# A change to a kernel

A Trainium2 kernel in Tile. Each change is traced through the code before it is run; then its result is given, and at the end why.

## The inputs

The reference program's inputs, by name, type and shape:

~~~text
x: float32 [64, 64, 256]
cond_1024: float32 [64, 256]
L0_cond_conv_b: float32 [256]
L0_cond_Wp: float32 [256, 128]
L0_cond_bp: float32 [128]
L0_cond_Ws: float32 [256, 64]
L0_cond_bs: float32 [64]
L0_cond_A_log: float32 [64]
L0_cond_dt_log: float32 [64]
L0_cond_Wo: float32 [64, 256]
L0_cond_bo: float32 [256]
L0_attn_query_proj: float32 [16, 16, 256]
L0_attn_key_proj: float32 [16, 16, 256]
L0_attn_value_proj: float32 [16, 64, 256]
L0_attn_output_proj: float32 [256, 16, 64]
L0_cond2_weight: float32 [256, 256]
L0_ffn_norm1_w: float32 [256]
L0_ffn_w1: float32 [1024, 256]
L0_ffn_act_scale: float32 [1]
L0_ffn_act_bias: float32 [1]
L0_ffn_norm2_w: float32 [1024]
L0_ffn_w2: float32 [256, 1024]
L1_cond_Wx: float32 [256, 256]
L1_cond_Wh: float32 [256, 256]
L1_cond_b: float32 [256]
L1_attn_W_in: float32 [256, 1024]
L1_attn_W_conv: float32 [512, 1, 4]
L1_attn_b_conv: float32 [512]
L1_attn_W_xproj: float32 [512, 48]
L1_attn_W_dt: float32 [16, 512]
L1_attn_b_dt: float32 [512]
L1_attn_A_log: float32 [512, 16]
L1_attn_D: float32 [512]
L1_attn_W_out: float32 [512, 256]
L1_cond2_W_router: float32 [8, 512]
L1_cond2_router_bias: float32 [8]
L1_cond2_s_w1: float32 [2, 512, 256]
L1_cond2_s_w3: float32 [2, 512, 256]
L1_cond2_s_w2: float32 [2, 256, 512]
L1_cond2_r_w1: float32 [8, 256, 256]
L1_cond2_r_w2: float32 [8, 256, 256]
L1_ffn_Wg: float32 [8, 256]
L1_ffn_W1: float32 [8, 704, 256]
L1_ffn_W2: float32 [8, 704, 256]
L1_ffn_W3: float32 [8, 256, 704]
~~~

## The kernel

This version passes the check below. Parts that the changes do not touch are left out, as marked.

~~~python
import math
from collections import deque
from contextlib import ExitStack
from itertools import chain, cycle, islice, repeat
from types import SimpleNamespace
import concourse.bass as bass
import concourse.tile as tile
from concourse import mybir
from concourse.bass import ts
from concourse.masks import make_identity
from concourse._compat import with_exitstack
F32 = mybir.dt.float32
# ... lines 13 to 16 left out
AX = mybir.AxisListType
PSUM = bass.MemoryType.PSUM
P = 128
B, L, D = 64, 64, 256
NT = B * L
CH = 512
NCH = NT // CH
KD = D // P
CB = CH // L
NTT = NT // P
EPS = 1e-8
MAGIC = 12582912.0
def setup(ctx, tc, a):
    nc = tc.nc
    g = SimpleNamespace(nc=nc, tc=tc, a=a)
    const = ctx.enter_context(tc.tile_pool(name="const", bufs=1))
# ... lines 33 to 36 left out
    g.ones = const.tile([P, 1], F32, name="one")
    nc.vector.memset(g.ones, 1.0)
    g.condT = const.tile([P, KD, B], F32, name="condT")
    nc.sync.dma_start(g.condT, a["condT"].rearrange("(k p) b -> p k b", p=P))
# ... lines 41 to 46 left out
def banks(g):
    stack = ExitStack()
    g.psum, g.tag = stack.enter_context(g.tc.tile_pool(name="psum", bufs=4, space=PSUM)), None
    return stack.close
def bank(g, shape=(P, CH), dt=F32, tag="ps"):
    tag = g.tag or tag
    return g.psum.tile(list(shape), dt, tag=tag, name=tag)
def column(ap):
    return ap.unsqueeze(1)
def softplus(nc, z, t1, t2):
    nc.scalar.activation(t1, z, AF.Abs)
    nc.scalar.activation(t1, t1, AF.Exp, scale=-1.0)
    nc.vector.tensor_scalar(t2, t1, 1.0, None, ALU.add)
    nc.vector.scalar_tensor_tensor(t1, t2, 1.0, t1, ALU.subtract, ALU.subtract)
# ... lines 61 to 63 left out
def rsqrt(nc, v, r, t):
    nc.scalar.activation(r, v, AF.Sqrt)
    nc.vector.reciprocal(r, r)
    nc.vector.tensor_mul(t, r, r)
    nc.vector.tensor_mul(t, t, v)
    nc.vector.tensor_scalar(t, t, -0.5, 1.5, ALU.mult, ALU.add)
    nc.vector.tensor_mul(r, r, t)
# ... lines 71 to 91 left out
def conditioned_scan(g, keep, loads, between):
    nc, tc, a = g.nc, g.tc, g.a
    N = a["Ws"].shape[1]
    HB = B // 2
    cs = keep.tile([P, HB, L], F32, name="cs")
    with tc.tile_pool(name="cv", bufs=1) as cvp:
        cv = cvp.tile([P, B, P], F32, name="cv")
        with tc.tile_pool(name="toeplitz", bufs=1) as tp:
            T = tp.tile([P, L, P], F32, name="T")
            xl = tp.tile([P, B, P], F32, name="xl")
# ... lines 102 to 109 left out
            for i in range(P // 8):
                ps = bank(g, (P, 8, B), tag=("ps", "acc")[i % 2])
# ... lines 112 to 119 left out
        with tc.tile_pool(name="scan", bufs=1) as sp, tc.tile_pool(name="conv", bufs=2) as cp2:
# ... lines 121 to 126 left out
            nc.vector.tensor_scalar(small[:, 1:2], small[:, 0:1], -1.0, 1.0, ALU.mult, ALU.add)
# ... lines 128 to 130 left out
            for c in range(NCH // 2):
                chunks = (c, c + NCH // 2)
                convs = []
                for h in range(2):
                    conv = cp2.tile([P, KD, CB, L], F32, name=f"conv{h}")
                    for q in range(2):
                        ps = bank(g, (P, 4, KD, L), tag="acc")
                        for j in range(4):
                            nc.tensor.transpose(ps[:, j], cv[:, chunks[h] * CB + q * 4 + j, :], g.ident)
                        nc.scalar.activation(
                            conv[:, 0, ts(q, 4), :], ps[:, :, 0, :], AF.Identity, bias=w.conv_b[:, 0:1]
# ... lines 142 to 146 left out
                for i, (lhs, rhs) in enumerate(((w.Wp[:, :, 0:N], convs), (w.Wp[:, :, N : 2 * N], convs), (w.Ws, xs))):
                    ps = bank(g)
# ... lines 149 to 154 left out
                    f = AF.Tanh if i == 1 else AF.Identity
                    nc.scalar.activation(flat(t), ps, f, bias=w.col[:, i : i + 1])
# ... lines 157 to 161 left out
                nc.vector.scalar_tensor_tensor(flat(sB), flat(sB), dt, flat(sU), ALU.mult, ALU.mult)
                nc.vector.tensor_tensor_scan(flat(t1), flat(dec), flat(sB), 0.0, ALU.mult, ALU.add)
                nc.vector.tensor_mul(cs[:, ts(c, CB), :], t1, sC)
    return cs
def attention_loads(g, pool, raw):
    nc, a = g.nc, g.a
    w = SimpleNamespace()
    w.H, w.K, w.V = 16, 16, 64
    HK, HV = w.H * w.K, w.H * w.V
    w.raw = raw.tile([P, KD, 2 * HK + HV], F32, name="Wraw")
    for src, n0 in ((a["WqT"], 0), (a["WkT"], HK), (a["WvT"], 2 * HK)):
# ... lines 173 to 181 left out
def attention_weights(g, pool, raw, w):
    nc, a = g.nc, g.a
    HK, HV = w.H * w.K, w.H * w.V
    w.Wqkv = pool.tile([P, 2 * HK], F32, name="Wqk")
    w.Wv = pool.tile([P, HV // P, L], F32, name="Wv")
    nb = 2 * HK // P
    w.b = pool.tile([P, nb + HV // P], F32, name="bqkv")
    w.bqk, w.bv = w.b[:, :nb].rearrange("p (a b) -> p a b", a=2), w.b[:, nb:]
    W, Wo, bo = w.raw, w.Wo, w.bo
    ps = bank(g)
# ... lines 192 to 194 left out
    ps = bank(g)
    for k in range(KD):
        nc.tensor.matmul(ps, Wo[:, k, :], W[:, k, : 2 * HK], start=(k == 0), stop=(k == KD - 1))
    evict(nc, 0, w.Wqkv, ps)
    ps = bank(g, (P, HV // P, L))
    for i in range(HV // P):
        for k in range(KD):
            nc.tensor.matmul(ps[:, i, :], W[:, k, 2 * HK + i * P : 2 * HK + (i + 1) * P], Wo[:, k, :L], start=(k == 0), stop=(k == KD - 1))
    evict(nc, 1, w.Wv, ps)
    ps = bank(g)
    for i in range(W.shape[2] // P):
        for k in range(KD):
            nc.tensor.matmul(ps[:, i : i + 1], W[:, k, ts(i, P)], bo[:, k : k + 1], start=(k == 0), stop=(k == KD - 1))
    nc.vector.tensor_copy(w.b, ps[:, : W.shape[2] // P])
    some = raw.tile([P, KD + 1], F32, name="some")
    nc.vector.tensor_scalar(some[:, :KD], bo, 0.0, None, ALU.not_equal)
    nc.vector.tensor_reduce(some[:, KD:], some[:, :KD], AX.X, ALU.add)
    ps = bank(g)
    nc.tensor.matmul(ps[0:1, 0:1], some[:, KD:], g.ones, start=True, stop=True)
    w.any = pool.tile([1, 1], I32, name="any")
    nc.vector.tensor_copy(w.any, ps[0:1, 0:1])
    m8 = pool.tile([P, 8], F32, name="mask8")
    nc.gpsimd.memset(m8, 1.0 / math.sqrt(w.K))
    nc.gpsimd.affine_select(
        out=m8, in_=m8, compare_op=ALU.is_ge, fill=0.0, base=0, pattern=[[-w.K, 8]], channel_multiplier=1
    )
    nc.gpsimd.affine_select(
        out=m8, in_=m8, compare_op=ALU.is_ge, fill=0.0, base=w.K - 1, pattern=[[w.K, 8]], channel_multiplier=-1
    )
    w.mask = pool.tile([P, 4], F32, name="mask")
    for r in range(2):
        nc.vector.tensor_copy(w.mask[ts(r, L), :], m8[ts(r, L), ts(r, 4)])
    w.bq = pool.tile([P, HK // P, 4], F32, name="bq")
    for i in range(HK // P):
        nc.vector.tensor_scalar(w.bq[:, i, :], w.mask, w.bqk[:, 0, i : i + 1], None, ALU.mult)
    return w
def value_weights(g, w, v, out, scale=1.0):
    nc = g.nc
    for i in range(0, w.H // 2, 2):
        ps = bank(g, (P, 2, D), tag="acc")
        for j in range(2):
            for r in range(2):
# ... lines 237 to 264 stand in the diff
    UT = CH // 2
    UB = CB // 2
    NU = NT // CH
    xh = g.xT.rearrange("p k (h t) -> p k h t", h=2)
    half = lambda i: slice(i * L, (i + 1) * L)
    with (
# ... lines 271 to 302 stand in the diff
            ps = [bank(g, (P, 2, 4, L)) for _ in range(2)]
            for hg in range(2):
                for r in range(2):
                    for j in range(2):
                        b = i * 2 + j
                        nc.tensor.matmul(
                            ps[r][half(j), hg], v.k[half(r), hg, h, ts(b, L)], v.q[half(r), hg, h, b], start=True, stop=True
                        )
            for r in range(2):
                m = mx.rearrange("p (hg r i) -> p r hg i", r=2, i=4)[:, r]
                nc.vector.tensor_reduce(m, ps[r], AX.X, ALU.max)
                nc.vector.tensor_tensor(
                    E.rearrange("p (hg r i) n -> p r hg i n", r=2, i=4)[:, r],
                    ps[r],
                    m.unsqueeze(3).to_broadcast([P, 2, 4, L]),
                    ALU.subtract,
                )
            nc.scalar.activation(E, E, AF.Exp)
            z = p2.tile([P, H], F32, name="z")
            nc.vector.tensor_reduce(z, E, AX.X, ALU.add)
            nc.vector.reciprocal(z, z)
            nc.gpsimd.tensor_mul(E, E, z.unsqueeze(2).to_broadcast([P, H, L]))
            return E
        def values(u, v, h, i, E):
            ps = [bank(g, (P, H // 2, L), tag="acc") for _ in range(2)]
            Er = E.rearrange("p (o r) n -> p r o n", r=2)
            s = keys(u, i)
            for r in range(2):
                for j in range(2):
                    nc.tensor.matmul(ps[j][half(r)], s[half(j), half(h)], Er[half(j), r], start=True, stop=True)
            for j in range(2):
                nc.scalar.copy(v.o[:, :, h, ts(i * 2 + j, L)], ps[j])
        def project_out(u, v):
            for k in range(KD):
                ps = bank(g, (P, 2, UT), tag="acc")
                for o in range(H // 2):
                    nc.tensor.matmul(ps, M[:, o, ts(k, P)], v.o[:, o], start=(o == 0), stop=(o == H // 2 - 1))
                x = xh[:, k, :, ts(u, UT)]
                nc.vector.tensor_add(x, x, ps)
        late = []
        def follow():
            u, v, h, i, E = late.pop(0)
# ... lines 345 to 361 stand in the diff
    nc, a = g.nc, g.a
    w = SimpleNamespace()
    w.F = a["ffn0_w1T"].shape[1]
    w.Wc = pool.tile([P, KD, D], F32, name="Wc")
    nc.sync.dma_start(w.Wc, a["cond2_w"].rearrange("(k p) n -> p k n", p=P))
    w.w1 = pool.tile([P, KD, w.F], F32, name="w1")
    nc.sync.dma_start(w.w1, a["ffn0_w1T"].rearrange("(k p) n -> p k n", p=P))
    w.w2 = pool.tile([P, w.F // P, D], F32, name="w2")
    nc.sync.dma_start(w.w2, a["ffn0_w2T"].rearrange("(k p) n -> p k n", p=P))
    w.n1 = pool.tile([P, D], F32, name="n1")
    nc.sync.dma_start(w.n1, a["norm1_w"].partition_broadcast(P))
    w.n2 = pool.tile([P, w.F], F32, name="n2")
    nc.sync.dma_start(w.n2, a["norm2_w"].partition_broadcast(P))
    w.act = pool.tile([P, 2], F32, name="act")
    nc.sync.dma_start(w.act[:, 0:1], a["act_scale"].partition_broadcast(P))
    nc.sync.dma_start(w.act[:, 1:2], a["act_bias"].partition_broadcast(P))
    return w
def ternary(g, pool, w, ones, name):
    nc = g.nc
# ... lines 381 to 395 stand in the diff
    NF = F // P
    T = 2
    TP = T * P
    NP = NT // TP
    BP = TP // L
    with (
        tc.tile_pool(name="f1", bufs=1) as p1,
# ... lines 403 to 427 stand in the diff
                junk = p1.tile([P, n], BF16, name=f"junk{n}")
                nc.scalar.activation(junk, x[:, t, :], AF.Square, accum_out=ss[:, t : t + 1])
            return ss
        def quantized(x, ss, wn, mean, n):
            st = p3.tile([P, 7, T], F32, name=f"st{n}")
            v, rs, t, most, am, sc, back = (st[:, i, :] for i in range(7))
            nc.gpsimd.tensor_scalar(v, ss, 1.0 / n, EPS, ALU.mult, ALU.add)
            nc.scalar.activation(rs, v, AF.Sqrt)
            nc.vector.reciprocal(rs, rs)
            nc.gpsimd.tensor_mul(t, rs, rs)
            nc.gpsimd.tensor_mul(t, t, v)
            nc.gpsimd.tensor_scalar(t, t, -0.5, 1.5, ALU.mult, ALU.add)
            nc.gpsimd.tensor_mul(rs, rs, t)
            nc.gpsimd.tensor_scalar(most, rs, 127.0 / 1e-5, None, ALU.mult)
            nc.vector.tensor_tensor(x, x, wn.unsqueeze(1).to_broadcast([P, T, n]), ALU.mult)
            nc.vector.tensor_reduce(am, x, AX.X, ALU.max, apply_absolute_value=True)
            nc.vector.reciprocal(sc, am)
            nc.vector.scalar_tensor_tensor(sc, sc, 127.0, most, ALU.mult, ALU.min)
            nc.gpsimd.tensor_mul(back, am, rs)
            nc.gpsimd.tensor_scalar(back, back, 1e-5, mean, ALU.max, ALU.mult)
            q = p2.tile([P, T, n], BF16, name=f"q{n}")
            for i in range(T):
                nc.vector.tensor_scalar(x[:, i, :], x[:, i, :], sc[:, i : i + 1], MAGIC, ALU.mult, ALU.add)
            nc.vector.tensor_scalar(q, x, MAGIC, 127.0, ALU.subtract, ALU.min)
            return q, back
        def product(p, v):
            tok = ts(p, TP)
            xs = p2.tile([P, KD, BP, L], F32, name="xs")
            nc.gpsimd.tensor_tensor(
                xs,
                g.xT[:, :, tok].rearrange("p k (b l) -> p k b l", l=L),
                ys[:, :, ts(p, BP)].unsqueeze(3).to_broadcast([P, KD, BP, L]),
                ALU.mult,
# ... lines 461 to 463 left out
            for t in range(T):
                ps = bank(g, (P, 2, D))
                for k in range(KD):
                    nc.tensor.matmul(ps[:, 0, :], xs2[:, k, ts(t, P)], w.Wc[:, k, :], start=(k == 0), stop=(k == KD - 1))
                for j in range(2):
                    b = p * BP + 2 * t + j
                    nc.tensor.matmul(ps[ts(j, L), 1, :], g.ident[:B, b : b + 1].to_broadcast([B, L]), d, start=True, stop=True)
# ... lines 471 to 474 left out
        def quantize_in(p, v):
            v.q1, v.back1 = quantized(v.gm, v.ss1, w.n1, m1, D)
        def turn(p, v):
            pt = bank(g, (P, KD, TP), BF16)
# ... lines 479 to 483 left out
        def up(p, v):
            v.h = p3.tile([P, T, F], F32, name="h")
            for t in range(T):
                for f in range(F // CH):
                    ps = bank(g)
                    for k in range(KD):
                        nc.tensor.matmul(ps, v.qT[:, k, ts(t, P)], w1q[:, k, ts(f, CH)], start=(k == 0), stop=(k == KD - 1))
                    nc.scalar.activation(v.h[:, t, ts(f, CH)], ps, AF.Relu, scale=v.back1[:, t : t + 1])
                h = v.h[:, t, :]
                nc.scalar.activation(h, h, AF.Square)
                nc.vector.tensor_scalar(h, h, w.act[:, 0:1], w.act[:, 1:2], ALU.mult, ALU.add)
            v.ss = square_sums(v.h, F)
        def quantize(p, v):
            v.q2, v.back2 = quantized(v.h, v.ss, w.n2, m2, F)
        def turn_back(p, v):
            v.q2T = p2.tile([P, T, NF, P], BF16, name="q2T")
            for t in range(T):
                pt = bank(g, (P, NF, P), BF16, tag="acc")
# ... lines 502 to 504 left out
        def down(p, v):
            po = bank(g, (P, KD, TP), tag="acc")
            for t in range(T):
                ps = bank(g, tag="acc")
                for f in range(NF):
                    nc.tensor.matmul(ps[:, :D], v.q2T[:, t, f, :], w2q[:, f, :], start=(f == 0), stop=(f == NF - 1))
                o = p2.tile([P, D], F32, name="o")
                nc.scalar.activation(o, ps[:, :D], AF.Copy, scale=v.back2[:, t : t + 1])
# ... lines 513 to 518 left out
        pairs = [SimpleNamespace() for _ in range(NP)]
# ... lines 520 to 534 left out
def rnn(g, w, hs):
    nc = g.nc
    xv = g.xT.rearrange("p k (b t) -> p k b t", t=L)
    TB = CH // B
    def ahead(t0, ps):
        for o in range(KD):
            for half in range(2):
                for k in range(KD):
                    nc.tensor.matmul(
                        ps[o].rearrange("p t b -> p b t")[:, ts(half, B // 2), :],
                        w.Wx[:, k, ts(o, P)],
                        xv[:, k, ts(half, B // 2), t0 : t0 + TB],
                        start=(k == 0 and half == 0),
# ... lines 548 to 551 left out
    banks_ = lambda: [bank(g, (P, TB, B), tag=("ps", "acc")[o]) for o in range(KD)]
    now = banks_()
    for _ in ahead(0, now):
        pass
    for t0 in range(0, L, TB):
        after = banks_()
        pieces = ahead(t0 + TB, after) if t0 + TB < L else iter(())
        for t in range(t0, t0 + TB):
            for k in range(KD):
                prev = hs[:, k, :, t - 1] if t else g.condT[:, k, :]
                for o in range(KD):
                    nc.tensor.matmul(
                        now[o][:, t - t0, :],
# ... lines 565 to 570 left out
            for o in range(KD):
                nc.scalar.activation(hs[:, o, :, t], now[o][:, t - t0, :], AF.Tanh, bias=w.b[:, o : o + 1])
            next(pieces, None)
        now = after
# ... lines 575 to 577 left out
    w.I = a["m_xproj"].shape[0]
    w.S = a["m_A_log"].shape[1]
# ... lines 580 to 598 left out
def mamba(g, w, hs, beside):
    nc, tc = g.nc, g.tc
    NI, S, R = w.NI, w.S, w.R
    W = R + 2 * S
# ... lines 603 to 605 left out
    PI = 2
# ... lines 607 to 611 left out
    nc.vector.tensor_scalar(w.A, w.A, -1.0, None, ALU.mult)
    hs2 = hs.rearrange("p k b t -> p k (b t)")
    seq = lambda t: t.rearrange("p (b l) -> p b l", l=L)
    with (
        tc.tile_pool(name="m1", bufs=1) as p1,
        tc.tile_pool(name="m2", bufs=2) as p2,
        tc.tile_pool(name="m3", bufs=3) as p3,
        tc.tile_pool(name="m5", bufs=5) as p5,
        tc.tile_pool(name="mps", bufs=1, space=PSUM) as pp,
    ):
        tags = cycle(("mp", "yp0", "yp1", "cb"))
        one = lambda: pp.tile([P, CH], F32, tag=next(tags), name="mp")
# ... lines 624 to 627 left out
        rows = 2 * 32 + S
        parts = [p1.tile([rows, CH], BF16, name=f"parts{i}") for i in range(2)]
        for t in parts:
            nc.gpsimd.memset(t, 0.0)
        unit = p1.tile([P, 2], F32, name="unit")
        for i in range(2):
            nc.gpsimd.memset(unit[:, i : i + 1], 1.0 - 2.0 * i)
        pick = p1.tile([rows, S], BF16, name="pick")
# ... lines 636 to 639 left out
        def head(c, v):
# ... lines 641 to 643 left out
            v.dbc = p2.tile([W, CH], F32, name="dbc")
            v.parts = parts[c % 2]
            for i in range(NI):
                ps = one()
# ... lines 648 to 652 left out
                nc.scalar.activation(acc, ps, AF.Identity, bias=w.col[:, 0, i : i + 1], scale=w.taps[:, i, 3:4])
                for s in range(1, 4):
                    to = seq(acc)[:, :, s:]
                    nc.vector.scalar_tensor_tensor(
                        to, seq(ps)[:, :, : L - s], w.taps[:, i, 3 - s : 4 - s], to, ALU.mult, ALU.add
# ... lines 658 to 661 left out
            ps = one()
            for i in range(NI):
                nc.tensor.matmul(ps[:W, :], w.Wxp[:, i, :], v.xc[:, i, :], start=(i == 0), stop=(i == NI - 1))
                if i < NI - 1:
                    yield MID
            nc.scalar.copy(v.dbc, ps[:W, :])
            v.B = tc.dram_tile((S, CH), F32, name=f"B{c}")
            nc.sync.dma_start(v.B, v.dbc[R : R + S, :])
            r = slice(C0, W)
# ... lines 671 to 675 left out
            for i0 in range(0, NI, PI):
# ... lines 677 to 679 left out
                t2 = p1.tile([P, PI, CH], F32, name="t2")
                for i in range(PI):
                    ps = one()
                    nc.tensor.matmul(ps, w.Wdt[:, ts(i0 + i, P)], v.dbc[:R, :], start=True, stop=True)
                    nc.scalar.activation(z[:, i, :], ps, AF.Relu, bias=w.col[:, 1, i0 + i : i0 + i + 1])
                    nc.scalar.activation(u[:, i, :], ps, AF.Abs, bias=w.col[:, 1, i0 + i : i0 + i + 1])
                    yield
                nc.scalar.activation(u, u, AF.Exp, scale=-1.0)
                nc.scalar.activation(t2, u, AF.Identity, bias=unit[:, 0:1])
                for i in range(PI):
                    ps = one()
                    nc.scalar.activation(ps, t2[:, i, :], AF.Identity, bias=unit[:, 1:2])
# ... lines 692 to 698 left out
        def gates(c, v, i0):
            sz = p2.tile([P, PI, CH], F32, name="sz")
            v.sz.append(sz)
            for i in range(PI):
                ps = one()
# ... lines 704 to 712 left out
        def spread_b(v, n):
            t = p2.tile([P, NB, CH], F32, name="Bn")
            nc.sync.dma_start(t, v.B[n : n + NB, :].partition_broadcast(P))
            return t
        def spread_c(v, n):
            t = pp.tile([P, CH], F32, name="cb")
            nc.tensor.matmul(t, pick[:, n : n + 1].to_broadcast([rows, P]), v.parts, start=True, stop=True)
            return t
        def finish(c, v, i0, yT):
            for i in range(PI):
                ps = one()
# ... lines 724 to 726 left out
                nc.vector.scalar_tensor_tensor(y, y, w.col[:, 2, i0 + i : i0 + i + 1], ps, ALU.mult, ALU.add)
                nc.gpsimd.tensor_mul(y, y, v.sz[i0 // PI][:, i, :])
                yield
        def project(c, v):
            nonlocal others
            x = p2.tile([P, KD, CH], F32, name="x")
            nc.sync.dma_start(x, g.x[:, :, ts(c, CH)])
            to = x if c + 1 < NCH else hs2[:, :, :CH]
            yield
            for k in range(KD):
                ps = one()
                for i in range(NI):
                    nc.tensor.matmul(ps, w.Wout[:, i, ts(k, P)], v.xc[:, i, :], start=(i == 0), stop=(i == NI - 1))
                    if i % 2 and i < NI - 1:
                        yield MID
                nc.vector.tensor_add(to[:, k, :], x[:, k, :], ps)
                yield
            nc.sync.dma_start(g.x[:, :, ts(c, CH)], to)
            if c + 1 < NCH:
                for _ in others:
                    pass
                others = beside(c, x)
        vs = [SimpleNamespace() for _ in range(NCH)]
        hbs, decays = {}, {}
        Bn = None
        def inputs(s):
# ... lines 753 to 758 left out
            nc.gpsimd.tensor_mul(hb, vs[c].dx[p], Bn[:, n % NB, :].unsqueeze(1).to_broadcast([P, PI, CH]))
        def decay(s):
# ... lines 761 to 763 left out
            for i in range(PI):
                nc.scalar.activation(
# ... lines 766 to 768 left out
                    scale=w.A[:, p * PI + i, n : n + 1],
                )
        for _ in head(0, vs[0]):
            pass
        tags = repeat("mp")
        AHEAD = 2
# ... lines 775 to 779 left out
        urgent, pieces, others = iter(()), iter(()), iter(())
        mid = None
        for s in range(LAST):
            c, j = divmod(s, STEPS)
            p, n = divmod(j, S)
            now = vs[c]
            if j == 0:
                ahead = head(c + 1, vs[c + 1]) if c + 1 < NCH else iter(())
                pieces = chain(pieces, gates(c, now, 0), islice(ahead, 2 * NI + 1), gates(c, now, PI), ahead)
# ... lines 789 to 834 left out
        for _ in chain(urgent, others):
# ... lines 836 to 844 left out
def top2_masks(g, pool, sel, rank, n, first_rank):
    nc = g.nc
    first = pool.tile([P, n, NE], F32, name="first")
# ... lines 848 to 877 left out
        rows = NE * chunks * CH
# ... lines 879 to 883 left out
def packed(g):
    nc, tc, a = g.nc, g.tc, g.a
    H = a["moe_r1"].shape[1] // NE
# ... lines 887 to 914 left out
class Routing:
# ... lines 916 to 924 left out
        self.before = tile([P, P], BF16, "before")
        self.ones = tile([P, P], BF16, "onesb")
# ... lines 927 to 946 left out
        self.row = tile([P, 2, self.ntt], mybir.dt.int32, "row")
# ... lines 948 to 954 left out
        both = work.tile([P, n, NE], BF16, name="both")
# ... lines 956 to 967 left out
        ps = bank(self.g, (P, n, NE))
        nc.tensor.matmul(ps, self.before, both, start=True, stop=False)
        nc.tensor.matmul(ps, self.ones, front, start=False, stop=True)
        at = work.tile([P, n, NE], F32, name="at")
# ... lines 972 to 1000 left out
    def read(self, out, row, n, sent=None):
# ... lines 1002 to 1019 left out
        for at, n, rows, lo, hi, row in parts:
# ... lines 1021 to 1046 left out
    def counts(self, work):
        nc = self.g.nc
        ps = bank(self.g, (P, NE))
        total = work.tile([P, NE], BF16, name="total")
        nc.vector.tensor_copy(total, self.seen)
        nc.tensor.matmul(ps, self.ones, total, start=True, stop=True)
        n = work.tile([P, NE], F32, name="n_e")
        nc.vector.tensor_copy(n, ps)
        first = work.tile([P, NE], F32, name="first_t")
        nc.gpsimd.iota(first, [[self.reg, NE]], base=0, channel_multiplier=0, allow_small_or_imprecise_dtypes=True)
        return n, first
    def ends(self, work, count, name):
        nc = self.g.nc
        one = work.tile([P, NE], F32, name=f"one{name}")
# ... lines 1061 to 1065 left out
    def early(self, pool):
# ... lines 1067 to 1069 left out
        with self.g.tc.tile_pool(name=f"{self.name}_table0", bufs=1) as work:
            n, first = self.counts(work)
# ... lines 1072 to 1083 left out
    def tiles(self, pool):
        nc = self.g.nc
        ntl = self.ntl - (EARLY if self.taken is not None else 0)
        out = self.tables(pool, ntl + NHT, "tiles")
        with self.g.tc.tile_pool(name=f"{self.name}_table", bufs=1) as work:
# ... lines 1089 to 1091 left out
            unit = work.tile([P, NE, 2, nk], F32, name="unit")
# ... lines 1093 to 1106 left out
            first = col("first_h")
# ... lines 1108 to 1113 left out
def scores(g, work, W, x, bias=None, one=False):
    nc = g.nc
    ps = bank(g)
# ... lines 1117 to 1132 left out
class Experts:
    def __init__(self, g, pools, packed):
        self.g, self.packed = g, packed
        self.p2, self.p3, self.py, self.pw = pools
    def run(self, sections):
# ... lines 1138 to 1153 left out
        def turn(v):
            S = v.S
# ... lines 1156 to 1165 left out
            at = self.p2.tile([P, TR // P], F32, name="at")[:, :S]
# ... lines 1167 to 1191 left out
        tiles = order()
# ... lines 1193 to 1197 left out
        for _ in range(self.AHEAD):
# ... lines 1199 to 1201 left out
        while ahead:
            yield TILE
            now = ahead.popleft()
# ... lines 1205 to 1211 left out
def in_order(tc, ap, engines, most):
    ins, values = tc.nc.values_load_multi_w_load_instructions(
        ap,
        engines=engines,
        min_val=0,
        max_val=most,
# ... lines 1218 to 1222 left out
class Gelu(Experts):
    AHEAD = 4
    def weights(self, v, w):
        self.H = H = self.g.a["moe_r1"].shape[1] // NE
        v.w1 = w[:, : KD * H].rearrange("p (k n) -> p k n", k=KD)
        v.w2 = w[:, KD * H :].rearrange("p (k d) -> p k d", d=D)
    def up(self, v):
        nc = self.g.nc
        n = self.H // P
        ps = bank(self.g, (P, n, TR))[:, :, : v.rows]
        for j in range(n):
            for k in range(KD):
                nc.tensor.matmul(ps[:, j, :], v.w1[:, k, ts(j, P)], v.xT[:, k, :], start=(k == 0), stop=(k == KD - 1))
# ... lines 1236 to 1238 left out
    def parts(self, v, s):
        return [(v.h[:, j, ts(s, P)], v.w2[:, j, :]) for j in range(self.H // P)]
class Swiglu(Experts):
    AHEAD = 2
# ... lines 1243 to 1248 left out
    def up(self, v):
# ... lines 1250 to 1252 left out
        for i in range(full + 1):
            ps = bank(g, (P, 2, TR))[:, :, : v.rows]
# ... lines 1255 to 1277 left out
class Mixture:
    SENDS = {4: (0,), 5: (1,), 6: (2, 3)}
    def __init__(self, g, pool, shared, x):
# ... lines 1281 to 1293 left out
        ps = bank(g)
        for k in range(KD):
            nc.tensor.matmul(ps[:NE, :B], self.Wr[:, KD + k, :], g.condT[:, k, :], start=(k == 0), stop=(k == KD - 1))
        self.cond = pool.tile([NE, B], F32, name="rcond")
        nc.vector.tensor_copy(self.cond, ps[:NE, :B])
# ... lines 1299 to 1301 left out
    def beside(self, c, x, work):
        g = self.g
        pt = yield from scores(g, work, self.Wr[:, :KD, :], x, self.cond[:, ts(c, CB)], one=True)
# ... lines 1305 to 1314 left out
    def choose(self, i, work):
# ... lines 1316 to 1321 left out
        nc.vector.tensor_tensor(sel, s, self.rb.unsqueeze(1).to_broadcast([P, n, NE]), ALU.add)
# ... lines 1323 to 1325 left out
        two = work.tile([P, n, 2], F32, name="two")
        for j in range(2):
            mine = work.tile([P, n, NE], F32, name="mine")
            nc.vector.tensor_mul(mine, s, masks[j])
            nc.vector.tensor_reduce(two[:, :, j], mine, AX.X, ALU.add)
        den = work.tile([P, n], F32, name="den")
        big = work.tile([P, n], F32, name="big")
        nc.vector.tensor_add(den, two[:, :, 0], two[:, :, 1])
        nc.gpsimd.tensor_scalar(big, den, 1e-9, 0.25, ALU.is_gt, ALU.mult)
        nc.gpsimd.tensor_scalar(den, den, 1e-9, None, ALU.add)
        nc.vector.reciprocal(den, den)
        nc.vector.tensor_mul(den, den, big)
        nc.gpsimd.tensor_scalar(big, big, -0.5, 0.125, ALU.mult, ALU.add)
        wide = lambda t: t.unsqueeze(2).to_broadcast([P, n, 2])
        nc.vector.tensor_tensor(two, two, wide(den), ALU.mult)
        nc.vector.tensor_tensor(tags[:, :, WT - D : WT - D + 2], two, wide(big), ALU.add)
        yield
    def send(self, c, work, pool, x=None):
# ... lines 1344 to 1348 left out
        rows = pool.tile([P, TT, RW], F32, name="rows")
        nc.gpsimd.tensor_copy(rows[:, :, D:], self.tags[:, ts(c, TT), :])
        for half in range(2):
            ps = bank(g, (P, 2, D))
            for t in range(2):
                for k in range(KD):
                    nc.tensor.transpose(ps[:, t, ts(k, P)], x[:, k, ts(half * 2 + t, P)], g.ident)
            nc.scalar.copy(rows[:, ts(half, 2), :D], ps)
            yield
        yield from self.routings[c // MLOT].send(c, rows)
    def shared(self, c, x, work):
        g, nc = self.g, self.g.nc
        NS = self.s1.shape[2] // P
        UT = CH // 2
        for u in range(2):
            xu = x[:, :, ts(u, UT)]
            h = work.tile([P, NS, UT], F32, name="sh")
            for w in (self.s1, self.s3):
                for i in range(NS):
                    if i % 2 == 0:
                        ps = bank(g, (P, 2, UT))
                    for k in range(KD):
                        nc.tensor.matmul(ps[:, i % 2, :], w[:, k, ts(i, P)], xu[:, k, :], start=(k == 0), stop=(k == KD - 1))
                    if i % 2:
# ... lines 1373 to 1375 left out
                        else:
                            up = work.tile([P, 2, UT], F32, name="up")
# ... lines 1378 to 1383 left out
            ps = bank(g, (P, 2, D))
# ... lines 1385 to 1391 left out
            to = self.made[c * CH + u * UT : c * CH + (u + 1) * UT, :]
# ... lines 1393 to 1409 left out
class Gate:
# ... lines 1411 to 1417 left out
        self.rows = {}
    LOT = 2
    def chunk(self, c, rows, work, work2):
        g, nc = self.g, self.g.nc
        x = work2.tile([P, KD, CH], F32, name="x2T")
        for k in range(KD):
            ps = bank(g)
# ... lines 1425 to 1430 left out
        self.rows[c] = rows
# ... lines 1432 to 1434 left out
    def lot(self, i, work):
# ... lines 1436 to 1442 left out
        for j in range(2):
            mine = work.tile([P, n, NE], F32, name="mine")
            nc.vector.tensor_mul(mine, s, masks[j])
            nc.vector.tensor_reduce(tags[:, :, WT - D + j], mine, AX.X, ALU.add)
# ... lines 1447 to 1451 left out
def mixtures(g, mix, x, weights, out, last, work, close):
    nc, tc = g.nc, g.tc
    some = lambda pieces, n: deque(islice(pieces, n), 0)
    def tiles_on(tiles, n, *beside):
        at = 0
        for mark in tiles:
# ... lines 1458 to 1461 left out
            for pieces, many in beside:
                some(pieces, int(at * many) - int((at - 1) * many))
    with ExitStack() as ctx:
        pool = lambda name, bufs: ctx.enter_context(tc.tile_pool(name=name, bufs=bufs))
        p1 = pool("e1", 1)
        gate = Gate(g, p1, x)
        first, q2, q3, qy = pool("qw", Gelu.AHEAD + 1), pool("q2", 2), pool("q3", 2), pool("qy", 6)
# ... lines 1469 to 1471 left out
        tiles = Gelu(g, (q2, q3, qy, first), weights[0]).run(
# ... lines 1473 to 1476 left out
        others, shared = mix.rest(last, work, q3), mix.shared(NCH - 1, last, work)
        for _ in range(5):
            some(others, 1)
            some(shared, 3)
        tiles_on(tiles, n - Gelu.AHEAD + 1, (others, 0.6), (shared, 0.8))
        some(others, None)
        some(shared, None)
        tables1.append(moe1.tiles(p1))
        close()
        pw, p2, p3, py = pool("gw", Swiglu.AHEAD + 1), pool("g2", 2), pool("g3", 3), pool("gy", 4)
        pg, close_pg = scoped(tc, "gate", side="right")
        pg2, close_pg2 = scoped(tc, "gate2", side="right", bufs=2)
# ... lines 1489 to 1514 left out
        some(others, None)
        tables2.append(routing.early(p1))
        next(tiles2)
        some(tiles, None)
        others = gates(range(MLOT, NCH))
        some(tiles2, 7)
        tiles_on(tiles2, EARLY - Swiglu.AHEAD, (others, 1))
        some(others, None)
        close_pg2()
        close_pg()
        tables2.append(routing.tiles(p1))
        px, close_px = scoped(tc, "gx", side="right")
# ... lines 1527 to 1532 left out
        some(tiles2, None)
        for c in range(NCH):
# ... lines 1535 to 1537 left out
            for k in range(KD):
                po = bank(g, tag="acc")
# ... lines 1540 to 1552 left out
        close_px()
def scoped(tc, name, side=None, bufs=1):
    stack = ExitStack()
    kw = {"side": side} if side else {}
    return stack.enter_context(tc.tile_pool(name=name, bufs=bufs, **kw)), stack.close
@with_exitstack
def tile_adaln_attn_ffn_d2(ctx: ExitStack, tc: tile.TileContext, a: dict, out: bass.AP):
    g = setup(ctx, tc, a)
    close_banks = banks(g)
    p_fill, close_fill = scoped(tc, "fill")
    p_x, close_x = scoped(tc, "x")
    p_mid, close_mid = scoped(tc, "w_mid")
    p_attn, close_attn = scoped(tc, "w_attn")
    p_raw, close_raw = scoped(tc, "w_raw", side="right")
    w_attn = None
    def loads():
        nonlocal w_attn
        w_scan = scan_weights(g, p_attn)
        w_attn = attention_loads(g, p_attn, p_raw)
        residual(g, p_x)
        g.nc.sync.dma_start(w_attn.Wout, a["WoutT"].rearrange("(k p) n -> p k n", p=P))
        return w_scan
    def fold():
        attention_weights(g, p_attn, p_raw, w_attn)
        close_raw()
    cs = conditioned_scan(g, p_attn, loads, fold)
    w_ffn0 = ffn0_weights(g, p_mid)
# ... lines 1580 to 1588 stand in the diff
    w_mamba = mamba_weights(g, p_mamba)
    p_hs, close_hs = scoped(tc, "hs", side="right")
    hs = p_hs.tile([P, KD, B, L], F32, name="hs")
    rnn(g, w_rnn, hs)
    close_mid()
    close_x()
    mix = Mixture(g, p_mix, p_shared, rows)
    close_banks()
    work, close_work = scoped(tc, "beside", side="right")
    last = mamba(g, w_mamba, hs, lambda c, x: mix.beside(c, x, work))
    close_banks = banks(g)
    def close():
        for one in (close_work, close_hs, close_mamba, close_shared):
            one()
    mixtures(g, mix, rows["ffn1"], weights, out, last, work, close)
    close_banks()
    close_mix()
    close_fill()
def layout(np, i):
    def T(v):
        return np.swapaxes(v, -1, -2)
    x, cond = i["x"], i["cond_1024"]
    pad = np.zeros((L - 1, D), cond.dtype)
    m = {
        "xT": x.reshape(NT, D).T,
        "x_back": x[:, ::-1].transpose(1, 0, 2),
        "cond_pad": np.concatenate([pad, cond[::-1]]),
        "condT": cond.T,
# ... lines 1617 to 1654 left out
def kernel(**inputs):
# ... lines 1656 to 1669 left out
    return _np.ascontiguousarray(r.results[0]["out_dram"].T).reshape(B, L, D)
~~~

## The check

Each version is built for the chip and then run in the instruction-level simulator with its race detector on. The run must end, and the outputs must be finite and agree with the reference within bounds. A version can fail by a data race, a semaphore race, a deadlock, NaN or inf, wrong values, a read of memory that it has not written, or a refusal by the build. The simulator fills memory that was never written with NaN and refuses most reads of bytes that still belong to an earlier tile. Tile gives a tile its slot at its first write; tiles of one tag take their slots in the order in which the code first writes them, while other ready work may be reordered; a deadlock over slots is found when the kernel is built.

## Change 1, to the kernel above

~~~diff
--- before.py
+++ after.py
@@ -237,28 +237,28 @@
                 rows = slice(r * L, (r + 1) * L)
                 nc.tensor.matmul(ps[rows, j, :], v(i + j, rows), w.Wout[rows, i + j, :], start=True, stop=True)
         nc.vector.tensor_scalar(out[:, i : i + 2, :], ps, scale, None, ALU.mult)
-def attention(g, wa, cs):
+def attention(g, wa, cs, beside):
     nc, tc = g.nc, g.tc
+    cs2 = cs.rearrange("p b l -> p (b l)")
+    (some,) = nc.values_load_multi_w_load_instructions(wa.any, min_val=0, max_val=D)[1]
+    with tc.If(some > 0), tc.tile_pool(name="bias", bufs=1) as kp:
+        ones = kp.tile([P, P], F32, name="ones")
+        nc.vector.memset(ones, 1.0)
+        c = kp.tile([P, wa.H // 2, D], F32, name="c")
+        bv = lambda i, r: wa.bv[r, i : i + 1].to_broadcast([L, L])
+        attend(g, wa, cs2, lambda u, i: ones, c, iter([lambda: value_weights(g, wa, bv, c, 1.0 / L)]), [])
     with tc.tile_pool(name="keys", bufs=1) as kp:
         M = kp.tile([P, wa.H // 2, D], F32, name="M")
         rows = kp.tile([P, NT // CH, 2, P], F32, name="keys")
-        cs2 = cs.rearrange("p b l -> p (b l)")
-        def before():
-            value_weights(g, wa, lambda i, r: wa.Wv[r, i, :], M)
+        def keys():
             for i in range(NT // CH // 2):
                 ps = bank(g, (P, 2, 2, P), tag="acc")
                 for j in range(4):
                     nc.tensor.transpose(ps[:, j // 2, j % 2], cs2[:, ts(i * 4 + j, P)], g.ident)
                 evict(nc, 1, rows[:, ts(i, 2)], ps)
-        attend(g, wa, cs2, lambda u, i: rows[:, u, i], M, before)
-        for v in nc.values_load_multi_w_load_instructions(wa.any, min_val=0, max_val=D)[1]:
-            with tc.If(v > 0):
-                ones = kp.tile([P, P], F32, name="ones")
-                nc.vector.memset(ones, 1.0)
-                c = kp.tile([P, wa.H // 2, D], F32, name="c")
-                bv = lambda i, r: wa.bv[r, i : i + 1].to_broadcast([L, L])
-                attend(g, wa, cs2, lambda u, i: ones, c, lambda: value_weights(g, wa, bv, c, 1.0 / L))
-def attend(g, wa, cs2, keys, M, before):
+        first = (lambda: value_weights(g, wa, lambda i, r: wa.Wv[r, i, :], M), keys)
+        attend(g, wa, cs2, lambda u, i: rows[:, u, i], M, chain(first, beside[0]), beside[1])
+def attend(g, wa, cs2, keys, M, beside, last):
     nc, tc = g.nc, g.tc
     H = wa.H
     HK = H * wa.K
@@ -271,32 +271,31 @@
         tc.tile_pool(name="at2", bufs=2) as p2,
         tc.tile_pool(name="at3", bufs=3) as p3,
     ):
-        def project_in(u):
+        def unit():
             v = SimpleNamespace()
             v.q = p2.tile([P, 2, 2, UB, 4, L], F32, name="q")
             v.k = p2.tile([P, 2, 2, UT], F32, name="k")
             v.o = p2.tile([P, H // 2, 2, UT], F32, name="oT")
-            for i in range(2):
-                ps = [bank(g, (P, 2, UT)) for _ in range(2)]
+            return v
+        def project(u, v, i):
+            ps = [bank(g, (P, 2, UT)) for _ in range(2)]
+            for hg in range(2):
+                for h in range(2):
+                    W = wa.Wqkv[half(h), i * HK + hg * P : i * HK + (hg + 1) * P]
+                    nc.tensor.matmul(ps[h][:, hg, :], W, cs2[half(h), ts(u, UT)], start=True, stop=True)
+            for h in range(2):
                 for hg in range(2):
-                    for h in range(2):
-                        W = wa.Wqkv[half(h), i * HK + hg * P : i * HK + (hg + 1) * P]
-                        nc.tensor.matmul(ps[h][:, hg, :], W, cs2[half(h), ts(u, UT)], start=True, stop=True)
-                for h in range(2):
-                    for hg in range(2):
-                        if i:
-                            b = wa.bqk[:, 1, hg : hg + 1]
-                            nc.scalar.activation(v.k[:, hg, h, :], ps[h][:, hg, :], AF.Identity, bias=b)
-                        else:
-                            for j in range(4):
-                                nc.scalar.activation(
-                                    v.q[:, hg, h, :, j, :],
-                                    ps[h][:, hg, :].rearrange("p (b l) -> p b l", l=L),
-                                    AF.Identity,
-                                    bias=wa.bq[:, hg, j : j + 1],
-                                    scale=wa.mask[:, j : j + 1],
-                                )
-            return v
+                    if i:
+                        nc.scalar.activation(v.k[:, hg, h, :], ps[h][:, hg, :], AF.Identity, bias=wa.bqk[:, 1, hg : hg + 1])
+                        continue
+                    for j in range(4):
+                        nc.scalar.activation(
+                            v.q[:, hg, h, :, j, :],
+                            ps[h][:, hg, :].rearrange("p (b l) -> p b l", l=L),
+                            AF.Identity,
+                            bias=wa.bq[:, hg, j : j + 1],
+                            scale=wa.mask[:, j : j + 1],
+                        )
         def scores(v, h, i):
             E = p3.tile([P, H, L], F32, name="E")
             mx = p2.tile([P, H], F32, name="mx")
@@ -345,17 +344,22 @@
             values(u, v, h, i, E)
             if h and i:
                 project_out(u, v)
-        now = project_in(0)
+        nxt = unit()
+        for i in range(2):
+            project(0, nxt, i)
         for u in range(NU):
+            now, nxt = nxt, unit() if u + 1 < NU else None
             for i in range(2):
                 for h in range(2):
                     late.append((u, now, h, i, scores(now, h, i)))
-                    if not (u or i or h):
-                        before()
-                    if i and h and u + 1 < NU:
-                        now = project_in(u + 1)
+                    for piece in islice(beside, 1):
+                        piece()
+                    if nxt and i != h:
+                        project(u + 1, nxt, i)
                     if len(late) > 2:
                         follow()
+        for piece in chain(beside, last):
+            piece()
         while late:
             follow()
 def ffn0_weights(g, pool):
@@ -381,15 +385,40 @@
     n = w.shape[1] * w.shape[2]
     wq = pool.tile([P, w.shape[1], w.shape[2]], BF16, name=f"{name}q")
     s = pool.tile([P, 2], F32, name=f"{name}s")
-    nc.vector.tensor_reduce(s[:, 0:1], w, AX.XY, ALU.add, apply_absolute_value=True)
-    ps = bank(g)
-    nc.tensor.matmul(ps[:, 0:1], ones, s[:, 0:1], start=True, stop=True)
-    nc.vector.tensor_scalar(s[:, 0:1], ps[:, 0:1], 1.0 / (P * n), 1e-5, ALU.mult, ALU.max)
-    nc.vector.reciprocal(s[:, 1:2], s[:, 0:1])
-    nc.vector.tensor_scalar(w, w, s[:, 1:2], MAGIC, ALU.mult, ALU.add)
-    nc.vector.tensor_scalar(w, w, MAGIC, 1.0, ALU.subtract, ALU.min)
-    nc.vector.tensor_scalar(wq, w, -1.0, None, ALU.max)
-    return wq, s[:, 0:1]
+    def pieces():
+        yield lambda: nc.vector.tensor_reduce(s[:, 0:1], w, AX.XY, ALU.add, apply_absolute_value=True)
+        def mean():
+            ps = bank(g)
+            nc.tensor.matmul(ps[:, 0:1], ones, s[:, 0:1], start=True, stop=True)
+            nc.vector.tensor_scalar(s[:, 0:1], ps[:, 0:1], 1.0 / (P * n), 1e-5, ALU.mult, ALU.max)
+            nc.vector.reciprocal(s[:, 1:2], s[:, 0:1])
+        yield mean
+        yield lambda: nc.vector.tensor_scalar(w, w, s[:, 1:2], MAGIC, ALU.mult, ALU.add)
+        yield lambda: nc.vector.tensor_scalar(w, w, MAGIC, 1.0, ALU.subtract, ALU.min)
+        yield lambda: nc.vector.tensor_scalar(wq, w, -1.0, None, ALU.max)
+        yield lambda: nc.vector.tensor_scalar(s[:, 0:1], s[:, 0:1], 1.0 / 127.0, None, ALU.mult)
+    return wq, s[:, 0:1], pieces()
+def ffn0_prepared(g, pool, w):
+    nc = g.nc
+    ones = pool.tile([P, P], F32, name="ones")
+    nc.gpsimd.memset(ones, 1.0)
+    w.w1q, w.m1, one = ternary(g, pool, w.w1, ones, "w1")
+    w.w2q, w.m2, two = ternary(g, pool, w.w2, ones, "w2")
+    w.ys = ys = pool.tile([P, KD, B], F32, name="ys")
+    ysq = pool.tile([P, KD, B], F32, name="ysq")
+    wsq = pool.tile([P, KD, D], F32, name="wsq")
+    w.d = d = pool.tile([B, D], F32, name="d")
+    d2 = pool.tile([B, 2, D], F32, name="d2")
+    def squares():
+        nc.vector.tensor_scalar(ys, g.condT, 1.0 / math.sqrt(D), None, ALU.mult)
+        nc.vector.tensor_mul(ysq, ys, ys)
+        nc.vector.tensor_mul(wsq, w.Wc, w.Wc)
+    def sums():
+        ps = bank(g)
+        for k in range(KD):
+            nc.tensor.matmul(ps[:B, :D], ysq[:, k, :], wsq[:, k, :], start=(k == 0), stop=(k == KD - 1))
+        nc.vector.tensor_scalar(d2[:, 0, :], ps[:B, :D], EPS, None, ALU.add)
+    return chain(one, two, (squares, sums)), (lambda: rsqrt(nc, d2[:, 0, :], d, d2[:, 1, :]),)
 def ffn0(g, w):
     nc, tc = g.nc, g.tc
     F = w.F
@@ -403,25 +432,7 @@
         tc.tile_pool(name="f2", bufs=2) as p2,
         tc.tile_pool(name="f3", bufs=3) as p3,
     ):
-        ones = p1.tile([P, P], F32, name="ones")
-        nc.gpsimd.memset(ones, 1.0)
-        w1q, m1 = ternary(g, p1, w.w1, ones, "w1")
-        w2q, m2 = ternary(g, p1, w.w2, ones, "w2")
-        for m in (m1, m2):
-            nc.vector.tensor_scalar(m, m, 1.0 / 127.0, None, ALU.mult)
-        ys = p1.tile([P, KD, B], F32, name="ys")
-        nc.vector.tensor_scalar(ys, g.condT, 1.0 / math.sqrt(D), None, ALU.mult)
-        ysq = p1.tile([P, KD, B], F32, name="ysq")
-        nc.vector.tensor_mul(ysq, ys, ys)
-        wsq = p1.tile([P, KD, D], F32, name="wsq")
-        nc.vector.tensor_mul(wsq, w.Wc, w.Wc)
-        ps = bank(g)
-        for k in range(KD):
-            nc.tensor.matmul(ps[:B, :D], ysq[:, k, :], wsq[:, k, :], start=(k == 0), stop=(k == KD - 1))
-        d = p1.tile([B, D], F32, name="d")
-        d2 = p1.tile([B, 2, D], F32, name="d2")
-        nc.vector.tensor_scalar(d2[:, 0, :], ps[:B, :D], EPS, None, ALU.add)
-        rsqrt(nc, d2[:, 0, :], d, d2[:, 1, :])
+        w1q, m1, w2q, m2, ys, d = w.w1q, w.m1, w.w2q, w.m2, w.ys, w.d
         def square_sums(x, n):
             ss = p2.tile([P, T], F32, name=f"ss{n}")
             for t in range(T):
@@ -1580,9 +1591,11 @@
     w_rnn = rnn_weights(g, p_mid)
     rows = regions(g, p_fill)
     weights = packed(g)
-    attention(g, w_attn, cs)
+    p_ffn0, close_ffn0 = scoped(tc, "w_ffn0", side="right")
+    attention(g, w_attn, cs, ffn0_prepared(g, p_ffn0, w_ffn0))
     close_attn()
     ffn0(g, w_ffn0)
+    close_ffn0()
     p_mix, close_mix = scoped(tc, "w_mix", side="right")
     p_shared, close_shared = scoped(tc, "w_shared", side="right")
     p_mamba, close_mamba = scoped(tc, "w_mamba", side="right")
~~~

### Trace

1. The hunks in order.
 - `attention` gains `beside`. The bias pass moves ahead of the main pass, in its own pool "bias" with `ones` and `c`. `before` becomes two pieces, `value_weights` and `keys`.
 - `attend` takes `beside` and `last`. `project_in` splits into `unit` (tiles q, k, o of pool at2, bufs=2) and `project` (two tag "ps" banks).
 - The unit loop projects unit u+1 in two slots, issues one piece per slot, and drains the rest after the loop.
 - `ternary` returns its work as six closures.
 - `ffn0_prepared` holds `ones`, w1q, w2q, ys, ysq, wsq, d and d2. `ffn0` takes w1q, m1, w2q, m2, ys and d from `w`.
 - The top level opens "w_ffn0" on the right before attention and closes it after `ffn0`.

2. Is the conditional legal and fed? `w.any` is [1, 1], written by `nc.vector.tensor_copy(w.any, ps[0:1, 0:1])` in `attention_weights`, which runs through `fold` inside `conditioned_scan`, before `attention`. One element gives one value, so `(some,) =` unpacks. The scope is `with tc.If(some > 0), tc.tile_pool(...)`: the pool is entered last and left first, inside the block. `ones` and `c` are written and read only inside it, so an untaken branch leaves no later reader of unwritten bytes.

3. Does the bias pass order itself correctly? Its only piece is `value_weights(..., c, 1.0 / L)`. Slot 0 appends an item and takes that piece. `follow` first runs in slot 2, when `late` holds three. `c` is first read in `project_out`, reached only for h = i = 1. `values` reads `ones`, set before `attend`. Both passes only add into `g.xT`, so swapping them changes rounding order alone. Neither pass writes cs2.

4. Main pass: are `M` and `rows` written before they are read? The iterator is `chain(first, beside[0])`, and `islice(beside, 1)` takes one piece per slot from this true iterator. Slot 0 takes `value_weights` into M; slot 1 takes `keys`, whose four trips fill rows 0..7. Slot 2 takes the first ternary piece, and then `follow` calls `values` for (0, h=0, i=0), which reads `rows[:, 0, 0]`. The one-slot later issue of `keys` still precedes the first read.

5. Are q and k of the next unit complete, and do their two slots suffice? The prologue runs `project(0, nxt, 0)` and `project(0, nxt, 1)`. In unit u the slots in order are (i,h) = (0,0), (0,1), (1,0), (1,1). `i != h` holds in the second and third, with i = 0 and then i = 1, so q(u+1) and then k(u+1) are written once each. At u = 7, `nxt` is None and nothing is projected. The statement `now, nxt = nxt, unit() if ...` parses as a pair, so `now` is the projected unit. q(1) takes the second slot in unit 0. q(2), first written in unit 1's second slot, needs q(0), whose last reader is the `scores` in unit 0's fourth slot, earlier in the code. The same holds at q(7), against q(5).

6. Three `unit()` o-tiles can exist at once: o(u-1), o(u) and o(u+1), with bufs=2. Is that a slot deadlock? The slot comes at first write, in `values`. In unit 1, slot 0 follows (0, h=0, i=1) and slot 1 follows (0, h=1, i=1) when the items are taken in append order; the latter calls `project_out(0)`. Slot 2 is the first write of o(1), and o(2) is written first in unit 2's third slot. Its predecessor o(0) was finished in unit 1. No cycle forms.

7. E has three slots. E of item n needs E of item n-3, read by the `follow` that ended slot n-1. That read is earlier in the code than `scores` n, so the wait is satisfiable.

8. PSUM. Pool "psum" has two tags of four banks. `project` holds two "ps" tiles, both evacuated by the activations in the same call; `scores` holds two; `mean` and `sums` one each, evacuated within the piece. No tile of that tag waits on a later one. In `project`, h = 0 and h = 1 are different row tiles, and each writes its own `ps[h]`. The Trainium skill's PSUM page says different row tiles may not access one bank at once; here they have separate banks. The two hg columns in a bank are single matmuls, so a cleared bit of the other group loses no partial sum.

9. Closures in `ternary`: is any variable rebound before a piece runs? Each call has its own `w`, `wq`, `s` and `n`. Piece order is sum, mean, scale, subtract, clamp, then 1/127. The reciprocal in `mean` reads the undivided mean, before the last piece scales it. `mean` reads `ones`, filled by the gpsimd memset in `ffn0_prepared`, which runs as an argument before `attention`. All pieces are VectorE or TensorE with legal memories: PSUM is read only by VectorE, one tensor input each.

10. Do all pieces run? There are 2 + 6 + 6 + 2 = 16 against 8 × 4 = 32 slots, so they end in slot 15. `chain(beside, last)` then issues `rsqrt` after the loop. `sums` has already written `d2[:, 0, :]`; `squares` wrote ysq and wsq one piece earlier. `ffn0` then reads `w.w1q, w.m1, w.w2q, w.m2, w.ys, w.d`, every one assigned and filled. m1 and m2 are the scaled `s[:, 0:1]` views. In-place work on w1 and w2 has no other printed reader, and condT is only read.

11. Pool order and space. "w_raw" on the right was closed inside `fold`; "w_ffn0" closes before "w_mix" opens, so the right stack nests. If F = 1024, the most that `turn_back`'s one-bank tile permits, the new pool holds ones 512, w1q 4096, w2q 4096, ys 512, ysq 512, wsq 2048, d 1024, d2 2048 and two small s: about 14.5 KiB. Against it, `c` and `ones` (8.5 KiB) no longer coexist with M and rows, so the attention peak grows by about 6 KiB. Among the large printed items there are q 32, o 32, k 8, E 12, M and rows 16 KiB. Some weight and fill tiles are left out, so no total can be formed; no overflow follows from what is printed.

12. Weighing: no step produced a fault. The riskiest new access is `values` reading `rows` in slot 2, with `keys` issued only in slot 1; `if len(late) > 2:` closes it, with first-write allocation doing so for o. The remaining doubt is the unprinted space around attention. The forecast is that the version passes.

Verdict before the run: it passes the check (chance of passing: 83 in 100).

### Result

The version passed the check. It also gave the right result on a Trainium2 chip.

## Why change 1 passed

A near version failed with a data race:

~~~text
PsumBankConflict: PSUM bank conflict (core 0): PE WRITE(ps_2496) and the earlier PE WRITE(ps_2496) both use PSUM bank 0, partitions 0-31, and nothing orders them: the earlier instruction is PE instruction #415 and engine PE is only synchronized with PE instructions through #413. PSUM collision: two Tensor Engine matmuls from different row tiles (stationary operands at SBUF partitions 64 and 0, tiling mode 64x128) write the same PSUM bank quadrant (partitions 0-127 and 0-127) without ordering. The PE array runs different row tiles of one tiling mode concurrently; on trn2 this is NRT error 1004 (PSUM_COLLISION) at 4 or more fp32 columns per matmul and silently wrong sums at 1-2 columns.
[cut]
~~~

From that version to this one:

~~~diff
--- before.py
+++ after.py
@@ -280,21 +280,21 @@
         def project(u, v, i):
             ps = [bank(g, (P, 2, UT)) for _ in range(2)]
-            for n in range(2):
+            for hg in range(2):
                 for h in range(2):
-                    hg = (n + h) % 2
                     W = wa.Wqkv[half(h), i * HK + hg * P : i * HK + (hg + 1) * P]
-                    nc.tensor.matmul(ps[hg][:, h, :], W, cs2[half(h), ts(u, UT)], start=True, stop=True)
-            for hg in range(2):
-                if i:
-                    nc.scalar.activation(v.k[:, hg], ps[hg], AF.Identity, bias=wa.bqk[:, 1, hg : hg + 1])
-                    continue
-                for j in range(4):
-                    nc.scalar.activation(
-                        v.q[:, hg, :, :, j, :].rearrange("p h b l -> p (h b) l"),
-                        ps[hg].rearrange("p h (b l) -> p (h b) l", l=L),
-                        AF.Identity,
-                        bias=wa.bq[:, hg, j : j + 1],
-                        scale=wa.mask[:, j : j + 1],
-                    )
+                    nc.tensor.matmul(ps[h][:, hg, :], W, cs2[half(h), ts(u, UT)], start=True, stop=True)
+            for h in range(2):
+                for hg in range(2):
+                    if i:
+                        nc.scalar.activation(v.k[:, hg, h, :], ps[h][:, hg, :], AF.Identity, bias=wa.bqk[:, 1, hg : hg + 1])
+                        continue
+                    for j in range(4):
+                        nc.scalar.activation(
+                            v.q[:, hg, h, :, j, :],
+                            ps[h][:, hg, :].rearrange("p (b l) -> p b l", l=L),
+                            AF.Identity,
+                            bias=wa.bq[:, hg, j : j + 1],
+                            scale=wa.mask[:, j : j + 1],
+                        )
         def scores(v, h, i):
             E = p3.tile([P, H, L], F32, name="E")
~~~

The place easiest to break is `project`. Each matmul contracts over 64 partitions, `half(h)`, so h = 0 and h = 1 are two row tiles.

The line that keeps it right is `nc.tensor.matmul(ps[h][:, hg, :], W, cs2[half(h), ts(u, UT)], start=True, stop=True)`. The bank is chosen by h, so each bank receives writes from one row tile only. The removed `project_in` indexed `ps[h]` in the same way.

The near version wrote `ps[hg][:, h, :]` with `hg = (n + h) % 2`. Its order (h, hg) was (0,0), (1,1), (0,1), (1,0), so `ps[0]` received row tile 0 and later row tile 64 over all 128 output partitions. The message reports that kind of pair: stationary operands at partitions 64 and 0, mode 64x128, partitions 0-127, one tile `ps_2496`. The message names no source line, but the diff between the two versions changes nothing outside `project`, so the pair comes from there.

The deciding rule is in the PSUM page and in the message: TensorE queue order does not separate writes from different row tiles of one tiling mode to one bank quadrant. Disjoint columns do not help.

The other paired matmuls of `attend` also hold: `scores` writes `ps[r]` from `half(r)`, and `values` writes `ps[j]` from `half(j)`. In `value_weights` two row tiles do share a bank, but each writes its own output half, `ps[rows, j, :]`, so no quadrant gets both.

The trace in hindsight. The forecast was right. Step 8 decided it: it asks whether two row tiles share a bank and closes that with `ps[h]`, the very index that the near version changed. It leaves out the row tiles of `scores` and `values`, which hold by the same pattern, and those of `value_weights`, which hold by separate quadrants. "All pieces" in step 9 is read as the closures of `ternary` that the step is about: the last piece, `rsqrt`, also uses ScalarE. The counts of 16 pieces, 14.5 KiB and about 6 KiB growth recount correctly. Step 2 rests on left-out lines, since the call that runs `fold` inside `conditioned_scan` is not printed. Step 11 assumes F = 1024 and leaves the total open; the build settles that it fits. The run also settles that no slot deadlock arises from `unit`. Step 12 ranks the read of `rows` as riskiest, while the near version's run points to the bank index of `project`.

To carry over. When matmuls that contract over 64 partitions are regrouped or reordered, list for each PSUM bank quadrant the start partitions of the stationary operands that write it. Two different starts in one tiling mode need an ordering beyond TensorE's queue, even when their columns are disjoint.
